# A change to a kernel

A Trainium2 kernel in raw Bass. Each change is traced through the code before it is run; then its result is given, and at the end why.

## The inputs

From the reference program:

~~~python
kernel_name = 'mk_xattn_ffn_d2_seqx_r8_7f0c51'
~~~

The reference program's inputs, by name, type and shape:

~~~text
x: float32 [32, 128, 128]
ctx_1024: float32 [32, 77, 128]
mask_1x1xSxS2_ik0: int32 [1, 1, 128, 77]
L0_xattn_wq: float32 [1024, 128]
L0_xattn_wk: float32 [256, 128]
L0_xattn_wv: float32 [256, 128]
L0_xattn_wo: float32 [128, 1024]
L0_xattn_q_norm_w: float32 [64]
L0_xattn_k_norm_w: float32 [64]
L0_ffn_wg: float32 [8, 128]
L0_ffn_w1: float32 [8, 256, 128]
L0_ffn_w3: float32 [8, 256, 128]
L0_ffn_w2: float32 [8, 128, 256]
L1_xattn_w_q: float32 [128, 128]
L1_xattn_w_k: float32 [128, 128]
L1_xattn_w_v: float32 [128, 128]
L1_xattn_w_o: float32 [128, 128]
L1_ffn_wqkv: float32 [2, 128, 1536]
L1_ffn_q_scale: float32 [2, 64]
L1_ffn_k_scale: float32 [2, 64]
L1_ffn_wo: float32 [2, 512, 128]
L1_ffn_ln_g: float32 [2, 128]
L1_ffn_ln_b: float32 [2, 128]
L1_ffn_w1: float32 [2, 128, 682]
L1_ffn_b1: float32 [2, 682]
L1_ffn_w2: float32 [2, 341, 128]
L1_ffn_b2: float32 [2, 128]
~~~

## The kernel

This version passes the check below. Parts that the changes do not touch are left out, as marked.

~~~python
from contextlib import ExitStack
import numpy as np
import concourse.bass as bass
from concourse import mybir
F32 = mybir.dt.float32
F32R = mybir.dt.float32r
BF16 = mybir.dt.bfloat16
I32 = mybir.dt.int32
U32 = mybir.dt.uint32
ALU = mybir.AluOpType
ACT = mybir.ActivationFunctionType
AX = mybir.AxisListType
NB = 32
T = 128
D = 128
SK = 77
H0, HK0, DH0 = 16, 4, 64
NE, INTER = 8, 256
# ... lines 19 to 24 left out
GB = 4
# ... lines 26 to 31 left out
SEG = 2
NBS = NB // SEG
TB = NBS * T // 128
ROOM = NBS * T + 128
NT = TB * 2 + NE
YROWS = NT * 128
ZROWS = (NE * ROOM + 128 + 2047) // 2048 * 2048
class It:
    def __init__(self, i, phase, n, unroll, part):
        self.i, self.phase, self.n, self.unroll, self.part = i, phase, n, unroll, part
        self.static = type(i) is int
    def b(self, lag):
        if self.static and not 0 <= self.i - lag < self.n:
            return None
        return self.i - lag
    def m(self, lag, size):
        return (self.phase - lag) % size
    def seen(self, lag):
        return not self.static or self.i >= lag
    def upto(self, lag, base=0):
        last = min(self.i - lag, self.n - 1) if self.static else self.i - lag
        return last + base + 1
def pipeline(eng, n, lags, unroll, body, parts=None, between=None):
    assert lags % unroll == 0 and (n - lags) % unroll == 0
    ends = (parts or []) + [n]
    for i in range(lags):
        body(It(i, i % unroll, n, unroll, 0))
    for part, end in enumerate(ends):
        first = lags if part == 0 else ends[part - 1]
        assert (end - first) % unroll == 0
        if part > 0 and between is not None:
            between(part - 1)
        with eng.Fori(first, end - unroll + 1, unroll) as r:
            for u in range(unroll):
                body(It(r + u, u, n, unroll, part))
    for i in range(n, n + lags):
        body(It(i, i % unroll, n, unroll, len(ends) - 1))
    if between is not None:
        between(len(ends) - 1)
def past(b):
    return type(b) is not int or b >= 0
# ... lines 73 to 76 left out
def program(nc, out, x_in, ctx_in, mask_in, wq0_in, wkv0_in, wo0_in, nrm0_in, wg_in, w1e_in, w3e_in, w2e_in,
            l1_in, wqkv_in, qks_in, wol_in, lng_in, w1l_in, b1l_in, w2l_in,
            ident_in, band_in, rot_in, keyi_in, head_in):
    with ExitStack() as ctx:
# ... lines 81 to 84 left out
        def at(name, shape, dt=F32):
            size = 2 if dt == BF16 else 4
            for n in shape[1:]:
                size *= n
            t = nc.alloc_sbuf_tensor_at(name, shape, dt, offset=room[0])
            room[0] += (size + 31) // 32 * 32
            assert room[0] <= nc.sbuf_usable_end, name
            return t
        R = [ctx.enter_context(nc.psum_tensor(f"slot{i}", [128, 2, 512], F32)) for i in range(4)]
        def bank(k):
            return R[k // 2][:, k % 2, :]
        X = at("X", [128, NB, D])
# ... lines 97 to 100 left out
        ident = at("ident", [128, 128])
# ... lines 102 to 109 left out
        keyi = at("keyi", [128, GB, NE])
# ... lines 111 to 114 left out
        expert = at("expert", [128, NE])
        region = at("region", [128, NE])
        steps = at("steps", [128, NBS])
# ... lines 118 to 124 stand in the diff
        r_["id"] = at("r_id", [128, NB, 2])
        r_["oh"] = at("r_oh", [128, 4, 2, NE])
        r_["M"] = at("r_M", [128, 4, NE], BF16)
        r_["Ms"] = at("r_Ms", [128, SEG, NE], BF16)
        r_["red"] = at("r_red", [128, NE])
        r_["pf"] = at("r_pf", [128, 4, NE])
        r_["t"] = at("r_t", [128, 4, 2, NE])
        r_["pr"] = at("r_pr", [128, NB, 2])
        r_["ps"] = at("r_ps", [128, 4, 2], U32)
        r_["pos"] = at("r_pos", [128, NB, 2], U32)
        r_["dl"] = at("r_dl", [128, NB])
        r_["w"] = at("r_w", [128, 2, NB])
        r_["dn"] = at("r_dn", [128, NB])
        h_ = {}
        h_["gt"] = at("h_gt", [128, NE, NBS])
# ... lines 140 to 142 left out
        h_["ge"] = at("h_ge", [128, NT, NE])
        h_["et"] = at("h_et", [128, NT])
        h_["gn"] = at("h_gn", [128, NT, NE])
        h_["st"] = at("h_st", [128, NT])
        h_["of"] = at("h_of", [128, NT])
        h_["ba"] = at("h_ba", [128, NT])
        table = {}
        h_["dx"] = at("h_dx", [128, SEG, NE])
        h_["eq"] = at("h_eq", [128, 2 * NBS, NE])
        h_["sh"] = at("h_sh", [128, 2 * NBS])
        for n in ("expert", "read"):
            table[n] = at("t_" + n, [128, SEG * NT], I32)
# ... lines 155 to 163 left out
        stage = at("stage", [128, 2, 2048])
# ... lines 165 to 219 left out
        c_ = {}
# ... lines 221 to 257 left out
        f["xn"] = at("f_xn", [128, GB, 128])
# ... lines 259 to 263 left out
        xs = [nc.dram_tensor(f"routed{h}", (ZROWS, D), F32, kind="Internal").ap() for h in range(SEG)]
        ys = nc.dram_tensor("answers", (SEG * YROWS, D), F32, kind="Internal").ap()
        made = {}
        def S(name):
            if name not in made:
                made[name] = sem(name)
            return made[name]
        def load(e):
            def laid(dst, src, done):
                names = "abcd"[:len(dst.shape) - 1]
                e.dma_start(dst[:].rearrange(f"p {' '.join(names)} -> p ({' '.join(names)})"), src).then_inc(S(done), 16)
            half = NB // 2 * D
            e.dma_start(stage[:, 0, 0:1024], wq0_in).then_inc(S("stage0_in"), 16)
            e.dma_start(stage[:, 1, 0:512], wkv0_in).then_inc(S("stage1_in"), 16)
            e.dma_start(X[:, 0:NB // 2, :], x_in[:, 0:half].rearrange("p (b d) -> p b d", d=D)).then_inc(S("x0_in"), 16)
            for dst, src in ((ident, ident_in), (band, band_in), (mask, mask_in), (nrm0, nrm0_in), (wg, wg_in)):
                laid(dst, src, "const_in")
            laid(ctx_sb, ctx_in, "ctx_in")
            e.dma_start(X[:, NB // 2:NB, :], x_in[:, half:2 * half].rearrange("p (b d) -> p b d", d=D)).then_inc(S("x1_in"), 16)
            for dst, src in ((wo0, wo0_in), (head, head_in), (keyi, keyi_in), (l1, l1_in), (wol, wol_in), (w2l, w2l_in),
                             (lng, lng_in), (b1l, b1l_in), (rot, rot_in), (qks, qks_in), (w2e, w2e_in)):
# ... lines 285 to 295 stand in the diff
        def split_act(e):
            for n, (dst, w) in enumerate(((wq0[0][:], 1024), (wkv0[0][:], 512))):
                e.wait_ge(S(f"stage{n}_in"), 16)
                e.activation(dst, stage[:, n, 0:w], ACT.Copy).then_inc(S("high"), 1)
            e.wait_ge(S("const_in"), 16 * N_CONST)
            e.activation(identb[:], ident[:], ACT.Copy).then_inc(S("high"), 1)
# ... lines 302 to 305 left out
        def staged_experts(n):
            return stage[:, n, :].rearrange("p (a b) -> p a b", b=INTER)
        def split_expert_act(e, n):
            e.wait_ge(S(f"stage{n}_in"), 32)
            e.activation(half_of_experts(w13[0], n), staged_experts(n), ACT.Copy).then_inc(S("high"), 1)
        def split_expert_dve(e, n):
            e.wait_ge(S("high"), 7 + n + 1)
            e.tensor_tensor(half_of_experts(w13[1], n), staged_experts(n), half_of_experts(w13[0], n).bitcast(F32),
                            ALU.subtract).then_inc(S("split"), 1)
        def split_dve(e):
# ... lines 316 to 322 left out
            for n, ((hi, lo), w) in enumerate(((wq0, 1024), (wkv0, 512))):
                e.wait_ge(S("high"), n + 1)
                e.tensor_tensor(lo[:], stage[:, n, 0:w], hi[:].bitcast(F32), ALU.subtract).then_inc(S("split"), 1)
# ... lines 326 to 334 left out
        def first_stats(e, n):
            b = n * ST
            e.wait_ge(S(f"x{2 * b // NB}_in"), 16)
            for u in range(ST):
                e.bn_stats(st[:, u, :], X[:, b + u, :]).then_inc(S("stat0"), 1)
# ... lines 340 to 367 left out
        A_PART = 24
        def a_tensor(e):
            e.wait_ge(S("split"), 2)
            e.wait_ge(S("const"), 4)
            e.wait_ge(S("counted"), 9)
            def logits(b):
                e.wait_ge(S("r_v"), count(b, 2, 4))
                e.matmul(R[1][:, 1, 128:128 + NE], r_["xT"][:], wg[:], start=True, stop=True).then_inc(S("r_p"), 1)
            def body(it):
                b = it.b(2)
                if b is not None:
# ... lines 379 to 384 left out
                    for c in range(8):
                        mm = e.transpose(R[1][:, c // 4, 128 * (c % 4):128 * (c % 4) + 128],
                                         a["q"][:, 128 * c:128 * c + 128], ident[:])
                    mm.then_inc(S("a_qT"), 1)
                b = it.b(1)
                if b is not None:
# ... lines 391 to 393 left out
                    if it.static:
# ... lines 395 to 406 left out
                if b is not None:
                    for half, slot in ((0, 2), (1, 3)):
# ... lines 409 to 415 left out
                        for c in range(8):
                            h = 8 * half + 4 * (c // 4) + 2 * (c % 2) + c // 2 % 2
                            mm = e.transpose(R[slot][0:SK, c // 4, 128 * (c % 4):128 * (c % 4) + 128], a["p"][:, h, :], ident[:])
# ... lines 419 to 426 left out
                b5 = it.b(5)
                if b5 is not None:
                    if it.seen(2):
                        e.wait_ge(S("a_qTe"), it.upto(2))
# ... lines 431 to 437 stand in the diff
                    e.wait_ge(S("a_kTe"), count(b))
                    for half, slot in ((0, 2), (1, 3)):
# ... lines 440 to 445 left out
                        if half == 1 and b5 is not None:
                            logits(b5)
# ... lines 448 to 452 left out
                if b5 is not None:
                    if b is None:
                        logits(b5)
                    if it.m(5, 4) == 3:
                        e.wait_ge(S("r_M"), count(b5))
                        e.wait_ge(S("r_Ms"), count(b5))
                        e.wait_ge(S("r_v"), count(b5, 4, 4))
                        e.matmul(R[1][:, 1, 160:192], upper[:], r_["M"][:].rearrange("p a b -> p (a b)"), start=True, stop=False)
                        for j in range(GB):
                            for k in range(j):
                                e.matmul(R[1][:, 1, 160 + NE * j:168 + NE * j], onesb[:], r_["M"][:, k, :], start=False, stop=False)
                            mm = e.matmul(R[1][:, 1, 160 + NE * j:168 + NE * j], onesb[:], r_["Ms"][:, it.part, :],
                                          start=False, stop=(j == GB - 1))
                        mm.then_inc(S("r_pf"), 4)
                b = it.b(3)
                if b is not None:
                    if b5 is not None:
                        e.wait_ge(S("r_v"), count(b5, 4, 4))
                        if it.m(5, 4) == 3:
                            e.wait_ge(S("r_ps"), count(b5))
                    if it.seen(1):
                        e.wait_ge(S("ac_v"), it.upto(1))
                    if it.static:
# ... lines 476 to 492 left out
                if b is not None:
                    e.wait_ge(S("ac_xn"), count(b))
                    e.transpose(R[0][:, 1, 384:512], a["xn"][:, it.m(0, 2), :], ident[:]).then_inc(S("ac_xTp"), 1)
                b = it.b(1)
                if b is not None:
                    e.wait_ge(S("a_k"), count(b, 3, 3))
                    for c in range(4):
                        mm = e.transpose(R[0][:, 1, SK * c:SK * c + SK],
                                         a["kn"][0:SK, c, :, :].rearrange("p a b -> p (a b)"), ident[0:SK, 0:SK])
                    mm.then_inc(S("a_pj"), 1)
                b = it.b(4)
                if b is not None:
                    if it.seen(1):
                        e.wait_ge(S("a_ev"), nth(it.upto(1), 3, 3))
                    if it.static:
# ... lines 508 to 513 left out
                if it.static and it.i == 3:
                    e.wait_ge(S("late_in"), 16 * N_LATE)
            def totals(h):
                e.wait_ge(S("ac_oTe"), (A_PART - 3 if h == 0 else NB))
# ... lines 518 to 524 stand in the diff
                if b is not None:
                    e.wait_ge(S("a_qT"), count(b))
                    e.activation(a["qT"][:].rearrange("p (a c) t -> p a (c t)", a=2), R[1][:], ACT.Copy).then_inc(S("a_qTe"), 1)
                b = it.b(1)
                if b is not None:
                    e.wait_ge(S("a_pj"), count(b, 1, 3))
                    if past(b - 1):
# ... lines 532 to 539 left out
                if b is not None:
                    e.wait_ge(S("a_pj"), count(b, 2, 3))
                    if past(b - 1):
# ... lines 543 to 545 left out
                    if past(b - 1):
# ... lines 547 to 561 left out
                if it.static and 2 <= it.i <= 3:
                    split_expert_act(e, it.i - 2)
            pipeline(e, NB, 8, 4, body, [A_PART])
# ... lines 565 to 575 left out
        def layernorm(e, src, dst, b, m):
            return e.tensor_scalar(dst[:, m:m + 1, :], rows(src, b), mv[:, bass.ds(b, 1), 0:1].rearrange("p a b -> p (a b)"),
                                   rs[:, bass.ds(b, 1)], ALU.subtract, ALU.mult)
        def a_vector(e):
            e.wait_ge(S("rs"), 1)
            def largest(b, it, half, slot):
                s = R[slot][:, :, 0:4 * SK].rearrange("p a (j k) -> p a j k", k=SK)
                h = slice(8 * half, 8 * half + 8)
                e.wait_ge(S(("ac_Sa", "ac_Sb")[half]), count(b))
                e.tensor_reduce(a["mx"][:, h], s, AX.X, ALU.max, negate=True).then_inc(S(("ac_mxa", "ac_mxb")[half]), 1)
                e.wait_ge(S("a_rq"), count(b))
                e.wait_ge(S(("ac_mxa", "ac_mxb")[half]), count(b))
                e.tensor_tensor(a["nm"][:, h], a["mx"][:, h], a["rq"][:, it.m(2, 2), h], ALU.mult)\
                    .then_inc(S(("a_nma", "a_nmb")[half]), 1)
            def step(b, n):
                return (b - 3) * 8 + 4 * n
            def chosen(b):
                e.wait_ge(S("r_v"), count(b, 4, 4))
                e.tensor_copy(r_["id"][:, bass.ds(b - 3, GB), :], r_["ix"][:, :, 0:2]).then_inc(S("r_g"), 4)
                e.tensor_tensor(r_["dl"][:, bass.ds(b - 3, GB)], r_["mx"][:, :, 1], r_["mx"][:, :, 0], ALU.subtract)\
                    .then_inc(S("r_dl"), 4)
                e.wait_ge(S("r_g"), step(b, 1))
                e.tensor_tensor(r_["oh"][:].rearrange("p a b k -> p (a b) k"),
                                r_["id"][:, bass.ds(b - 3, GB), :].rearrange("p a b -> p (a b)").unsqueeze(2).to_broadcast([128, 2 * GB, NE]),
                                expert[:].unsqueeze(1).to_broadcast([128, 2 * GB, NE]), ALU.is_equal).then_inc(S("r_g"), 4)
                e.wait_ge(S("r_g"), step(b, 2))
                e.tensor_tensor(r_["M"][:], r_["oh"][:, :, 0, :], r_["oh"][:, :, 1, :], ALU.add).then_inc(S("r_M"), 4)
            def places(b, h):
                e.wait_ge(S("r_pf"), count(b))
                e.tensor_tensor(r_["pf"][:], R[1][:, 1, 160:192].rearrange("p (a b) -> p a b", b=NE),
                                region[:].unsqueeze(1).to_broadcast([128, GB, NE]), ALU.add).then_inc(S("r_ps"), 4)
                e.tensor_reduce(r_["red"][:], r_["M"][:].rearrange("p a b -> p b a"), AX.X, ALU.add).then_inc(S("r_g"), 4)
                e.wait_ge(S("r_ps"), count(b))
                for k in range(2):
                    i = e.tensor_tensor(r_["t"][:, :, k, :], r_["oh"][:, :, k, :], r_["pf"][:], ALU.mult)
                i.then_inc(S("r_g"), 4)
                e.wait_ge(S("r_g"), step(b, 3))
                e.tensor_tensor(r_["Ms"][:, h, :], r_["Ms"][:, h, :], r_["red"][:], ALU.add).then_inc(S("r_Ms"), 4)
                e.wait_ge(S("r_g"), step(b, 4))
                e.tensor_reduce(r_["pr"][:, bass.ds(b - 3, GB), :], r_["t"][:], AX.X, ALU.add).then_inc(S("r_g"), 16)
                e.wait_ge(S("r_g"), step(b, 8))
                e.tensor_copy(r_["ps"][:], r_["pr"][:, bass.ds(b - 3, GB), :]).then_inc(S("r_at"), 4)
            def tables(h):
                w = h_
                n = slice(NT * h, NT * h + NT)
                e.wait_ge(S("r_n"), h + 1)
                e.tensor_tensor(w["gt"][:], R[1][:, 1, 192:192 + NE].unsqueeze(2).to_broadcast([128, NE, NBS]),
                                steps[:].unsqueeze(1).to_broadcast([128, NE, NBS]), ALU.is_gt).then_inc(S("r_nr"), 1)
                e.wait_ge(S("r_nr"), h + 1)
                e.tensor_reduce(w["nt"][:], w["gt"][:], AX.X, ALU.add).then_inc(S("h_"), 1)
# ... lines 626 to 628 left out
                e.tensor_reduce(w["cu"][:], w["cm"][:], AX.X, ALU.add).then_inc(S("h_"), 1)
                e.wait_ge(S("h_"), 9 * h + 3)
                e.tensor_tensor(w["ge"][:], tile[:].unsqueeze(2).to_broadcast([128, NT, NE]),
                                w["cu"][:].unsqueeze(1).to_broadcast([128, NT, NE]), ALU.is_ge).then_inc(S("h_"), 1)
                e.wait_ge(S("h_"), 9 * h + 4)
                e.tensor_reduce(w["et"][:], w["ge"][:], AX.X, ALU.add).then_inc(S("h_"), 1)
                e.tensor_tensor(w["gn"][:], w["ge"][:], w["nt"][:].unsqueeze(1).to_broadcast([128, NT, NE]), ALU.mult).then_inc(S("h_"), 1)
                e.wait_ge(S("h_"), 9 * h + 6)
                e.tensor_reduce(w["st"][:], w["gn"][:], AX.X, ALU.add).then_inc(S("h_"), 1)
                e.tensor_scalar(table["expert"][:, n], w["et"][:], float(NE - 1), None, ALU.min).then_inc(S("r_tab"), 1)
# ... lines 639 to 646 left out
                e.tensor_scalar(table["read"][:, n], w["ba"][:], float(NE * ROOM), None, ALU.min).then_inc(S("r_tab"), 1)
# ... lines 648 to 651 left out
            def answers(h):
                w = h_
                b = slice(NBS * h, NBS * h + NBS)
                flat2 = lambda t: t[:, b, :].rearrange("p a b -> p (a b)")
                e.wait_ge(S("h_dx"), 2 * h + 2)
                e.tensor_tensor(w["eq"][:], flat2(r_["id"]).unsqueeze(2).to_broadcast([128, 2 * NBS, NE]),
                                expert[:].unsqueeze(1).to_broadcast([128, 2 * NBS, NE]), ALU.is_equal).then_inc(S("r_w"), 1)
                e.wait_ge(S("r_w"), 4 * h + 1)
                e.tensor_tensor(w["eq"][:], w["eq"][:], w["dx"][:, h, :].unsqueeze(1).to_broadcast([128, 2 * NBS, NE]), ALU.mult)\
                    .then_inc(S("r_w"), 1)
                e.wait_ge(S("r_w"), 4 * h + 2)
                e.tensor_reduce(w["sh"][:], w["eq"][:], AX.X, ALU.add).then_inc(S("r_w"), 1)
                e.wait_ge(S("r_w"), 4 * h + 3)
                e.scalar_tensor_tensor(out=flat2(r_["pos"]), in0=w["sh"][:], scalar=float(h * YROWS), in1=flat2(r_["pr"]),
                                       op0=ALU.add, op1=ALU.add).then_inc(S("r_w"), 1)
            def sums(b, half):
                h = slice(8 * half, 8 * half + 8)
                e.wait_ge(S(("ac_expa", "ac_expb")[half]), count(b))
                e.tensor_reduce(a["sum"][:, h], a["p"][:, h, :], AX.X, ALU.add).then_inc(S("a_sum"), 1)
                e.wait_ge(S("a_sum"), count(b, 1 + 2 * half, 4))
                e.reciprocal(a["rc"][:, h], a["sum"][:, h]).then_inc(S("a_sum"), 1)
            def body(it):
                b = it.b(0)
                if b is not None:
                    layernorm(e, X, a["xn"], b, it.m(0, 2)).then_inc(S("ac_xn"), 1)
                b5 = it.b(5)
# ... lines 678 to 687 stand in the diff
                    e.tensor_copy(a["pT"][0:SK, 8:16, :].rearrange("p (a c) t -> p a (c t)", a=2), R[3][0:SK, :, :])\
                        .then_inc(S("ac_pTb"), 1)
                if b5 is not None:
                    e.wait_ge(S("r_p"), count(b5, 1, 2))
                    e.tensor_copy(r_["xT"][:], R[1][:, 1, 0:128]).then_inc(S("r_v"), 1)
                b = it.b(2)
                if b is not None:
                    largest(b, it, 0, 2)
                if b5 is not None:
                    e.wait_ge(S("r_p"), count(b5, 2, 2))
                    apart(e)
                    e.max(r_["mx"][:, m, :], R[1][:, 1, 128:128 + NE]).then_inc(S("r_v"), 1)
                    e.wait_ge(S("r_v"), count(b5, 3, 4))
                    apart(e)
                    e.max_index(r_["ix"][:, m, :], r_["mx"][:, m, :], R[1][:, 1, 128:128 + NE]).then_inc(S("r_v"), 1)
                    if m == 3:
                        chosen(b5)
                        places(b5, it.part)
                b = it.b(1)
                if b is not None:
                    e.wait_ge(S("a_k"), count(b, 1, 3))
                    e.tensor_reduce(a["ssk"][0:SK, :], a["sqk"][0:SK, :].rearrange("p (h d) -> p h d", d=DH0),
                                    AX.X, ALU.add).then_inc(S("a_var"), 1)
# ... lines 711 to 714 left out
                    e.tensor_reduce(a["ssq"][:], a["sq"][:].rearrange("p (h d) -> p h d", d=DH0), AX.X, ALU.add)\
                        .then_inc(S("a_var"), 1)
                b = it.b(2)
                if b is not None:
                    largest(b, it, 1, 3)
                b = it.b(1)
                if b is not None:
                    e.wait_ge(S("a_var"), count(b, 3, 4))
                    if past(b - 1):
# ... lines 724 to 747 left out
                if b4 is not None:
                    e.wait_ge(S("ac_wo"), count(b4))
                    e.tensor_tensor(rows(X, b4), rows(X, b4), R[0][:, 0:1, 0:128], ALU.add).then_inc(S("ac_add"), 1)
# ... lines 751 to 755 left out
                if b4 is not None:
                    e.wait_ge(S("ac_add"), count(b4))
                    apart(e)
                    e.bn_stats(st[:, 0, :], rows(X, b4)).then_inc(S("ac_bn"), 1)
                    stats_tail(e, b4, S("ac_bn"), S("ac_ag"), S("ac_ve"))
                if it.static and it.i < NB // ST:
                    if it.i >= 2:
                        split_expert_dve(e, it.i - 2)
                    if it.i < NB // ST - 1:
# ... lines 765 to 771 stand in the diff
            e.tensor_scalar(r_["w"][:, 0, :], r_["dn"][:], 1.0, None, ALU.add).then_inc(S("r_w"), 1)
            e.wait_ge(S("r_w"), 9)
# ... lines 774 to 782 left out
        def root(e, b):
            apart(e)
            return e.tensor_tensor(rs[:, bass.ds(b, 1)], mv[:, bass.ds(b, 1), 1:2].rearrange("p a b -> p (a b)"),
                                   nhalf[:, 0:1], ALU.pow)
        def scatter(e, it, j, lag):
            b = it.b(lag)
            if b is not None:
                e.wait_ge(S("r_at"), b + (GB - j))
# ... lines 791 to 803 stand in the diff
                    split_context(e, a, it, b)
                b = it.b(1)
                if b is not None:
                    e.wait_ge(S("a_ev"), count(b, 2, 3))
                    if past(b - 1):
# ... lines 809 to 813 left out
                    if past(b - 1):
# ... lines 815 to 824 left out
                if b is not None:
                    e.wait_ge(S("a_var"), count(b, 4, 4))
                    if past(b - 2):
# ... lines 828 to 833 left out
                if it.static and it.i < NB // ST - 1:
                    first_roots(e, it.i + 1)
# ... lines 836 to 842 stand in the diff
                e.wait_ge(S("a_pj"), count(it.i - 4, 2, 3))
            e.tensor_copy(t["c"][0][:, m:m + 1, :], rows(ctx_sb, b)).then_inc(S("ac_ch"), 1)
# ... lines 845 to 848 left out
        LAST = SEG * NT - 1
        def b_tensor(e):
            e.wait_ge(S("ac_add"), count(NB - 1))
            e.wait_ge(S("ac_xl"), count(NB - 1))
            e.wait_ge(S("a_kTe"), count(NB - 1))
# ... lines 854 to 859 stand in the diff
                    m = it.m(0, 4)
                    if past(b - 2):
                        e.wait_ge(S("b_xl"), count(b - 2))
                    e.wait_ge(S(f"b_x{m}"), 4 * (b - m) + 16)
                    e.transpose(bank(m % 2)[:, 0:128], t["x"][:, m, :], ident[:]).then_inc(S("b_T1"), 1)
# ... lines 865 to 871 stand in the diff
                    passes(e, bank(2 + q), [x[:, q, :] for x in t["xT"]],
                           [w[:, bass.ds(k, 1), :].rearrange("p a b -> p (a b)") for w in w13]).then_inc(S("b_H"), 1)
                b = it.b(2)
                if b is not None:
                    q = it.m(2, 2)
                    if past(b - 2):
                        e.wait_ge(S("b_gT"), count(b - 2))
                    e.wait_ge(S("b_g"), count(b))
                    for c in range(2):
                        mm = e.transpose(bank(4 + q)[:, 128 * c:128 * c + 128], t["g"][:, q, 128 * c:128 * c + 128], ident[:])
                    mm.then_inc(S("b_T2"), 1)
# ... lines 883 to 889 stand in the diff
                    for c in range(2):
# ... lines 891 to 897 stand in the diff
                b = it.b(0)
                if b is not None:
                    q = it.m(0, 2)
                    e.wait_ge(S("b_T1"), count(b))
                    if past(b - 2):
# ... lines 903 to 910 left out
                if b is not None:
                    q = it.m(2, 2)
                    if past(b - 2):
# ... lines 914 to 916 left out
            pipeline(e, SEG * NT, 4, 4, body)
        def b_vector(e):
            t = g_
            def body(it):
# ... lines 921 to 927 left out
                if b is not None:
                    q = it.m(1, 2)
                    if past(b - 2):
# ... lines 931 to 934 left out
                if b is not None:
                    m = it.m(3, 4)
                    e.wait_ge(S("b_Y"), count(b))
                    if past(b - 4):
                        e.wait_ge(S(f"b_out{m}"), 4 * (b - m))
                    e.tensor_copy(t["y"][:, m, :], bank(6 + m % 2)[:, 0:128]).then_inc(S("b_ye"), 1)
            pipeline(e, SEG * NT, 4, 4, body)
        def b_sync(e):
            t = g_
            def body(it):
                b = it.b(0)
                if b is not None:
                    m = it.m(0, 4)
                    k = e.value_load(table["read"][0:1, bass.ds(b, 1)], min_val=0, max_val=NE * ROOM)
                    if past(b - 4):
                        e.wait_ge(S("b_T1"), count(b - 4))
                    e.dma_start(t["x"][:, m, :], xs[it.part][bass.ds(k, 128), :]).then_inc(S(f"b_x{m}"), 16)
                b = it.b(8)
                if b is not None:
                    m = it.m(8, 4)
                    e.wait_ge(S("b_ye"), count(b))
                    e.dma_start(ys[bass.ds(b * 128, 128), :], t["y"][:, m, :]).then_inc(S(f"b_out{m}"), 16)
            def routed(h):
                if h < SEG:
                    e.wait_ge(S("r_tab"), 3 * h + 3)
                    for j in range(GB):
                        e.wait_ge(S(f"r_sc{j}"), 32 * (NBS // GB) * (h + 1))
            def between(part):
                if part + 1 < SEG:
                    routed(part + 1)
            routed(0)
            pipeline(e, SEG * NT, 8, 4, body, [NT], between)
        d_weights = ((0, slice(0, 1536), wqkv[0], 48), (1, slice(0, 1536), wqkv[1], 48),
                     (0, slice(0, 2 * HID), w1l[0], 64), (0, slice(2 * HID, 4 * HID), w1l[1], 64))
        def split_layers_act(e, n):
            half, cols, (hi, _), value = d_weights[n]
            e.wait_ge(S(f"stage{half}_in"), value)
            e.activation(hi[:], stage[:, half, cols], ACT.Copy).then_inc(S("high"), 1)
        def split_layers_dve(e, n):
            half, cols, (hi, lo), _ = d_weights[n]
            e.wait_ge(S("high"), 9 + n + 1)
            e.tensor_tensor(lo[:], stage[:, half, cols], hi[:].bitcast(F32), ALU.subtract).then_inc(S("split"), 1)
        def c_tensor(e):
            t = c_
# ... lines 979 to 981 left out
            def body(it):
                for half, slot in ((0, 2), (1, 3)):
                    b = it.b(5)
                    if b is not None:
# ... lines 986 to 992 left out
                        for k in range(8):
                            mm = e.transpose(R[1][0:SK, k // 4, 128 * (k % 4):128 * (k % 4) + 128],
                                             t["p"][:, it.m(5, 2), 8 * half + k, :], ident[:])
# ... lines 996 to 1048 left out
                if b is not None:
                    e.wait_ge(S("ac_xn"), count(b, base=NB))
                    e.transpose(R[0][:, 1, 128:256], t["xn"][:, it.m(2, 2), :], ident[:]).then_inc(S("ac_xTp"), 1)
# ... lines 1052 to 1057 left out
        def c_scalar(e):
            t = c_
# ... lines 1060 to 1062 left out
            def body(it):
# ... lines 1064 to 1086 left out
                if it.static and 0 <= it.i <= 3:
                    split_layers_act(e, it.i)
            pipeline(e, NB, 8, 4, body)
        def c_vector(e):
            t = c_
# ... lines 1092 to 1094 left out
            def largest(b, half, slot):
                s = R[slot][:, :, 0:4 * SK].rearrange("p a (j k) -> p a j k", k=SK)
                e.wait_ge(S(("ac_Sa", "ac_Sb")[half]), count(b, base=NB))
                e.tensor_reduce(t["nm"][:, 8 * half:8 * half + 8], s, AX.X, ALU.max, negate=True)\
                    .then_inc(S(("ac_mxa", "ac_mxb")[half]), 1)
            def body(it):
                b = it.b(2)
# ... lines 1102 to 1107 stand in the diff
                    e.wait_ge(S(f"c_g{m}"), 8 * (b - m) + 32)
                    for k in range(2):
                        if k == 1:
                            e.wait_ge(S("c_mix"), count(b, 1, 2))
                        e.scalar_tensor_tensor(out=rows(X, b), in0=t["yg"][:, m, k:k + 1, :], scalar=r_["w"][:, k, bass.ds(b, 1)],
                                               in1=rows(X, b), op0=ALU.mult, op1=ALU.add).then_inc(S("c_mix"), 1)
                    e.wait_ge(S("c_mix"), count(b, 2, 2))
                    apart(e)
                    e.bn_stats(st[:, 1, :], rows(X, b)).then_inc(S("c_st"), 1)
                    e.wait_ge(S("c_st"), count(b, 1, 3))
                    apart(e)
# ... lines 1119 to 1128 stand in the diff
                    e.scalar_tensor_tensor(out=t["qT"][1][:, it.m(3, 2), :], in0=R[0][:, 0, 0:128], scalar=float(DH1) ** -0.5,
                                           in1=t["qT"][0][:, it.m(3, 2), :].bitcast(F32), op0=ALU.mult, op1=ALU.subtract)\
# ... lines 1131 to 1154 left out
                if b4 is not None:
                    e.tensor_tensor(rows(X, b4), rows(X, b4), R[0][:, 1:2, 256:384], ALU.add).then_inc(S("ac_add"), 1)
                if b4 is not None:
                    e.wait_ge(S("ac_add"), count(b4, base=NB))
                    apart(e)
                    e.bn_stats(st[:, 0, :], rows(X, b4)).then_inc(S("ac_bn"), 1)
                    stats_tail(e, b4, S("ac_bn"), S("ac_ag"), S("ac_ve"), base=NB)
                if it.static and 0 <= it.i <= 3:
                    split_layers_dve(e, it.i)
                if it.static and it.i in (1, 2):
# ... lines 1165 to 1167 left out
            pipeline(e, NB, 8, 4, body)
        def c_pool(e):
            e.wait_ge(S("r_w"), 8)
            for m in range(4):
                e.wait_ge(S(f"b_out{m}"), 16 * SEG * NT // 4)
            def body(it):
                b = it.b(0)
                if b is not None:
                    m = it.m(0, 4)
                    if past(b - 4):
                        e.wait_ge(S("c_mix"), count(b - 4, 2, 2))
                    apart(e)
                    e.tensor_copy(c_["gi"][:, m, :], r_["pos"][:, bass.ds(b, 1), :].rearrange("p a b -> p (a b)")).then_inc(S("c_gi"), 1)
                    e.wait_ge(S("c_gi"), count(b))
                    apart(e)
                    for k in range(2):
                        e.indirect_dma_start(c_["yg"][:, m, k, :], None, ys[:, :],
                                             bass.IndirectOffsetOnAxis(ap=c_["gi"][:, m, k:k + 1], axis=0)).then_inc(S(f"c_g{m}"), 16)
                b = it.b(1)
                if b is not None:
                    e.wait_ge(S("c_st"), count(b, 3, 3))
                    root(e, b).then_inc(S("c_rs"), 1)
                b = it.b(2)
                if b is not None:
                    m = it.m(2, 4)
                    if past(it.i - 6):
                        e.wait_ge(S("c_proj"), count(it.i - 6))
                    apart(e)
                    e.tensor_copy(c_["c"][:, m:m + 1, :], rows(ctx_sb, b)).then_inc(S("ac_ch"), 1)
# ... lines 1197 to 1200 left out
            pipeline(e, NB, 8, 4, body)
        def load_d(e):
            e.wait_ge(S("b_Y"), LAST + 1)
            e.dma_start(stage[:, 0, 0:1536], wqkv_in[:, 0:1536]).then_inc(S("stage0_in"), 16)
            e.dma_start(stage[:, 1, 0:1536], wqkv_in[:, 1536:3072]).then_inc(S("stage1_in"), 16)
            e.wait_ge(S("split"), 5)
            e.dma_start(stage[:, 0, 0:4 * HID], w1l_in).then_inc(S("stage0_in"), 16)
# ... lines 1208 to 1219 left out
        def da_tensor(e, l):
            t, B = d, NB * l
            da_start(e, l)
            e.wait_ge(S("split"), 8)
            e.wait_ge(S("d_con"), 7)
            def body(it):
                b = it.b(2)
                if b is not None:
                    x = [x[:, it.m(2, 2), :] for x in t["hT"]]
                    if past(b - 1):
                        e.wait_ge(S("d_rot"), count(b - 1, 3, 3, base=B))
                    if past(b - 1):
# ... lines 1232 to 1287 left out
                if b is not None:
                    e.wait_ge(S(f"d_z_{it.m(1, 4)}"), 8 * (b + B) + 32 - 8 * it.m(1, 4))
                    e.transpose(R[1][:, 0, 128:256], t["z"][:, it.m(1, 4), :], ident[:]).then_inc(S("d_zT"), 1)
# ... lines 1291 to 1344 left out
        def da_vector(e, l):
            t, B = d, NB * l
            da_start(e, l)
            def body(it):
# ... lines 1349 to 1355 left out
                    e.tensor_tensor(t["on"][:, it.m(5, 2), :].rearrange("p (a j k) -> p a j k", a=2, j=4), o[:, :, :, 0:64],
                                    rc.unsqueeze(3).to_broadcast([128, 2, 4, 64]), ALU.mult).then_inc(S("d_div"), 1)
                b = it.b(0)
                if b is not None and l == 0:
                    e.tensor_scalar(rows(Z, b), rows(X, b), mv[:, bass.ds(b, 1), 0:1].rearrange("p a b -> p (a b)"),
                                    rs[:, bass.ds(b, 1)], ALU.subtract, ALU.mult).then_inc(S("d_zn"), 1)
# ... lines 1362 to 1403 left out
                b5 = it.b(5)
                if b5 is not None:
                    e.wait_ge(S("d_wo"), count(b5, base=B))
                    e.tensor_tensor(rows(Z, b5), rows(Z, b5), R[1][:, 0:1, 0:128], ALU.add).then_inc(S("d_add"), 1)
# ... lines 1408 to 1432 left out
        def da_sync(e, l):
# ... lines 1434 to 1438 left out
            def body(it):
                b = it.b(0)
                if b is not None:
# ... lines 1442 to 1448 left out
                    e.dma_start(d["z"][:, m:m + 1, 0:64], Z[:, bass.ds(b, 1), 0:64]).then_inc(S(f"d_z_{m}"), 16)
                    e.dma_start(d["z"][1:128, m:m + 1, 64:128], Z[0:127, bass.ds(b, 1), 64:128]).then_inc(S(f"d_z_{m}"), 16)
                b = it.b(5)
                if b is not None:
                    s = S(f"d_h2_{it.m(5, 4)}")
                    e.wait_ge(S("d_add"), count(b, base=B))
                    e.dma_start(H2[:, bass.ds(b, 1), 0:64], Z[:, bass.ds(b, 1), 0:64]).then_inc(s, 16)
                    e.dma_start(H2[1:128, bass.ds(b, 1), 64:128], Z[0:127, bass.ds(b, 1), 64:128]).then_inc(s, 16)
# ... lines 1457 to 1533 left out
                            i = e.tensor_scalar(t["xn"][:, j:j + 1, :], rows(H2, bj),
                                                mv[:, bass.ds(bj, 1), 0:1].rearrange("p a b -> p (a b)"), rs[:, bass.ds(bj, 1)],
                                                ALU.subtract, ALU.mult)
# ... lines 1537 to 1562 left out
        def df_sync(e):
            def body(it):
                b = it.b(2)
                if b is not None:
                    m = it.m(2, 2)
                    e.wait_ge(S("f_o"), count(b))
                    e.dma_start(out[:, bass.ds(b * 512, 512)], f["o"][:, m, :]).then_inc(S(f"out{m}"), 16)
# ... lines 1570 to 1664 left out
def kernel(**inputs):
# ... lines 1666 to 1670 left out
    for name, value in laid.items():
        value = np.ascontiguousarray(value)
        arrays["in_" + name] = value
        args[name + "_in"] = nc.dram_tensor("in_" + name, value.shape, mybir.dt.from_np(value.dtype), kind="ExternalInput").ap()
# ... lines 1675 to 1678 left out
~~~

## The check

Each version is built for the chip and then run in the instruction-level simulator with its race detector on. The run must end, and the outputs must be finite and agree with the reference within bounds. A version can fail by a data race, a semaphore race, a deadlock, NaN or inf, wrong values, a read of memory that it has not written, or a refusal by the build. The simulator fills memory that was never written with NaN and refuses most reads of bytes that still belong to an earlier tile. The race detector takes semaphore waits and drains, with what follows from them, as order. Queue order serves between TensorE's matmuls and transposes, except in the row-tile case below; on another engine it does not order a compute instruction's write after an earlier compute instruction's read, whatever the distance. It also counts as data races, when nothing orders them, two engines on one PSUM bank and 32-partition quadrant, reads included; two matmuls from different row tiles of one tiling mode into one bank and quadrant; and two Pool instructions in which different Q7 cores both read or both write the same 16 partitions, the cores being counted from each operand's start partition. A wait on an engine's compute instruction covers its earlier compute instructions. Most reads of SBUF or PSUM bytes last written under another tensor's name are refused, padding included.

## Change 1, to the kernel above

~~~diff
--- before.py
+++ after.py
@@ -118,7 +118,7 @@
         order = at("order", [128, NE, NE])
         tile = at("tile", [128, NT])
         r_ = {}
-        r_["xn"] = at("r_xn", [128, 4, 128])
+        r_["xn"] = at("r_xn", [128, 2 * GB, 128])
         r_["xT"] = at("r_xT", [128, 128])
         r_["mx"] = at("r_mx", [128, 4, 8])
         r_["ix"] = at("r_ix", [128, 4, 8], U32)
@@ -285,11 +285,10 @@
                 laid(dst, src, "late_in")
             e.wait_ge(S("zeros"), 1)
             nothing = zero[:].unsqueeze(1).to_broadcast([128, ZROWS // 512, 512])
+            for n, src in enumerate((w1e_in, w3e_in)):
+                e.wait_ge(S("split"), n + 1)
+                e.dma_start(stage[:, n, :], src).then_inc(S(f"stage{n}_in"), 16)
             for h in range(SEG):
-                if h == 1:
-                    for n, src in enumerate((w1e_in, w3e_in)):
-                        e.wait_ge(S("split"), n + 1)
-                        e.dma_start(stage[:, n, :], src).then_inc(S(f"stage{n}_in"), 16)
                 e.dma_start(xs[h].rearrange("(p r) d -> p (r d)", p=128).rearrange("p (r d) -> p r d", d=512), nothing)\
                     .then_inc(S(f"cleared{h}"), 16)
         N_CONST, N_LATE = 5, 11
@@ -431,7 +430,7 @@
                     if it.static and it.seen(4):
                         e.wait_ge(S("ac_oTe"), it.upto(4))
                     e.wait_ge(S("r_v"), count(b5, 1, 4))
-                    e.transpose(R[1][:, 1, 0:128], r_["xn"][:, it.m(5, 4), :], ident[:]).then_inc(S("r_p"), 1)
+                    e.transpose(R[1][:, 1, 0:128], r_["xn"][:, it.m(5, 8), :], ident[:]).then_inc(S("r_p"), 1)
                 b = it.b(2)
                 if b is not None:
                     e.wait_ge(S("a_qTe"), count(b))
@@ -518,7 +517,7 @@
                 e.wait_ge(S("r_Ms"), 4 + NBS * (h + 1))
                 e.matmul(R[1][:, 1, 192:192 + NE], onesb[:], r_["Ms"][:, h, :], start=True, stop=True).then_inc(S("r_n"), 1)
                 e.wait_ge(S("r_nr"), h + 1)
-            pipeline(e, NB, 8, 4, body, [A_PART], totals)
+            pipeline(e, NB, 8, 8, body, [A_PART], totals)
         def a_scalar(e):
             def body(it):
                 b = it.b(2)
@@ -678,10 +677,10 @@
                 if b5 is not None:
                     m = it.m(5, 4)
                     e.wait_ge(S("ac_rs"), count(b5))
-                    if past(b5 - 4):
-                        e.wait_ge(S(f"r_sc{m}"), 8 * (b5 - m))
+                    if past(b5 - 8):
+                        e.wait_ge(S(f"r_sc{m}"), 8 * (b5 - m) - 32)
                     apart(e)
-                    layernorm(e, X, r_["xn"], b5, m).then_inc(S("r_v"), 1)
+                    layernorm(e, X, r_["xn"], b5, it.m(5, 8)).then_inc(S("r_v"), 1)
                 b = it.b(3)
                 if b is not None:
                     e.wait_ge(S("ac_PTb"), count(b))
@@ -765,7 +764,7 @@
                         first_stats(e, it.i + 1)
                     else:
                         e.wait_ge(S("rs"), NB // ST)
-            pipeline(e, NB, 8, 4, body, [A_PART], tables)
+            pipeline(e, NB, 16, 8, body, [A_PART], tables)
             for h in range(SEG):
                 answers(h)
             e.wait_ge(S("r_ex"), 1)
@@ -791,13 +790,15 @@
                 apart(e)
                 for k in range(2):
                     e.indirect_dma_start(xs[it.part][:, :], bass.IndirectOffsetOnAxis(ap=r_["ps"][:, j, k:k + 1], axis=0),
-                                         r_["xn"][:, j, :], None).then_inc(S(f"r_sc{j}"), 16)
+                                         r_["xn"][:, it.m(lag, 8), :], None).then_inc(S(f"r_sc{j}"), 16)
         def a_pool(e):
             e.wait_ge(S("ctx_in"), 16)
             def body(it):
-                if it.phase > 0:
-                    scatter(e, it, it.phase - 1, 9)
-                if it.phase == 3:
+                if it.static and it.i == 7:
+                    e.wait_ge(S("cleared0"), 16)
+                if it.phase % 4 > 0:
+                    scatter(e, it, it.phase % 4 - 1, 9)
+                if it.phase % 4 == 3:
                     scatter(e, it, 3, 8)
                 b = it.b(0)
                 if b is not None:
@@ -836,7 +837,7 @@
             def cleared(h):
                 if h == 0:
                     e.wait_ge(S("cleared1"), 16)
-            pipeline(e, NB, 8, 4, body, [A_PART], cleared)
+            pipeline(e, NB, 8, 8, body, [A_PART], cleared)
         def split_context(e, t, it, b):
             m = it.m(0, 4)
             if past(it.i - 4):
@@ -854,6 +855,7 @@
             e.wait_ge(S("ac_expb"), count(NB - 1))
             e.wait_ge(S("split"), 4)
             t = g_
+            expert_of = [e.alloc_register(f"expert_of{j}") for j in range(8)]
             def body(it):
                 b = it.b(0)
                 if b is not None:
@@ -865,7 +867,9 @@
                 b = it.b(1)
                 if b is not None:
                     q = it.m(1, 2)
-                    k = e.value_load(table["expert"][0:1, bass.ds(b, 1)], min_val=0, max_val=NE - 1)
+                    if it.m(1, 4) == 0:
+                        e.load(expert_of[it.m(1, 8):it.m(1, 8) + 4], table["expert"][0:1, bass.ds(b, 4)])
+                    k = e.snap(expert_of[it.m(1, 8)], min_val=0, max_val=NE - 1)
                     if past(b - 2):
                         e.wait_ge(S("b_g"), count(b - 2))
                     e.wait_ge(S("b_xl"), count(b))
@@ -883,7 +887,7 @@
                 b = it.b(3)
                 if b is not None:
                     q = it.m(3, 2)
-                    k = e.value_load(table["expert"][0:1, bass.ds(b, 1)], min_val=0, max_val=NE - 1)
+                    k = e.snap(expert_of[it.m(3, 8)], min_val=0, max_val=NE - 1)
                     if past(b - 2):
                         e.wait_ge(S("b_ye"), count(b - 2))
                     e.wait_ge(S("b_gT"), count(b))
@@ -891,7 +895,7 @@
                         mm = e.matmul(bank(6 + q)[:, 0:128], t["gT"][:, q, c, :], w2e[:, bass.ds(2 * k + c, 1), :].rearrange("p a b -> p (a b)"),
                                       start=(c == 0), stop=(c == 1))
                     mm.then_inc(S("b_Y"), 1)
-            pipeline(e, SEG * NT, 4, 4, body)
+            pipeline(e, SEG * NT, 8, 8, body)
         def b_scalar(e):
             t = g_
             def body(it):
@@ -1102,6 +1106,10 @@
                 if b is not None:
                     e.wait_ge(S("c_rs"), count(b))
                     layernorm(e, X, t["xn"], b, it.m(2, 2)).then_inc(S("ac_xn"), 1)
+                b = it.b(4)
+                if b is not None:
+                    largest(b, 0, 2)
+                    largest(b, 1, 3)
                 b = it.b(1)
                 if b is not None:
                     m = it.m(1, 4)
@@ -1119,10 +1127,6 @@
                     e.bn_aggr(agg[:, 1, :], st[:, 1, :]).then_inc(S("c_st"), 1)
                     e.wait_ge(S("c_st"), count(b, 2, 3))
                     e.tensor_tensor(rows(mv, b), agg[:, 1:2, :], eps[:, 1:2, :], ALU.add).then_inc(S("c_st"), 1)
-                b = it.b(4)
-                if b is not None:
-                    largest(b, 0, 2)
-                    largest(b, 1, 3)
                 b = it.b(3)
                 if b is not None:
                     e.wait_ge(S("ac_v"), count(b, base=NB))
~~~

### Trace

1. The hunks, in order.
- H1: `r_["xn"]` grows from 4 to 8 slots.
- H2: `load` moves the w1e/w3e DMAs into `stage` (`split`, `stage{n}_in`) ahead of both clearing DMAs (`cleared{h}`, `xs[h]`).
- H3: the `a_tensor` transpose reads `r_["xn"]` slot `it.m(5, 8)`.
- H4: `a_tensor` unroll 4 to 8.
- H5: `a_vector` waits `r_sc{m}` at `8 * (b5 - m) - 32` under `past(b5 - 8)` and writes slot `it.m(5, 8)`.
- H6: `a_vector` pipeline lags 16, unroll 8.
- H7: `scatter` reads slot `it.m(lag, 8)`; `a_pool` gains a `cleared0` wait at trip 7; phases are taken modulo 4.
- H8: `a_pool` unroll 4 to 8.
- H9 to H11: eight registers `expert_of`; one `e.load` of 4 values from `table["expert"]` replaces two `value_load`s; `snap` reads them.
- H12: `b_tensor` lags 8, unroll 8.
- H13, H14: `largest` in `c_vector` moves ahead of the lag-1 block (`ac_Sa/b`, `ac_mxa/b`, `R[2]`, `R[3]`).

2. H1: growth is 4 × 128 × 4 = 2048 bytes a partition. The other allocations are left out, so no total can be formed against `sbuf_usable_end`.

3. Pipeline asserts. `a_tensor`, `a_pool`: 8 % 8, (32 − 8) % 8, parts 8 to 24 and 24 to 32, all multiples of 8. `a_vector`: lags 16, parts 16 to 24 and 24 to 32, each `Fori` one trip (`Fori(16, 17, 8)`, `Fori(24, 25, 8)`). `b_tensor`: TB = 16, NT = 40, n = 80, (80 − 8) % 8 = 0. All asserts hold. The phase is now `i % 8`, and `it.m(x, 4)` and `it.m(x, 2)` keep their values.

4. H6, why lags 16? With lags 8 the dynamic trip i = 8 has b5 = 3, `past` is true for a register, and the value would be 8·0 − 32. With lags 16 the first b5 inside a `Fori` is 11, m = 3, value 8·8 − 32 = 32. Static trips b5 = 3..7 skip the wait. The epilogue runs i = 32..47; `it.b` returns None past 31 + lag. Static trips 8..15 now reach the static blocks: `it.i < NB // ST`; `split_expert_dve` is paired with Act's trips 2..3 and `split` totals 4, so `NB // ST` = 4 and trips 8..15 add nothing. The `ac_rs` wait for b5 is unchanged. `it.part` is 0 for i < 24 and 1 after, as before.

5. H3, H5, H7, slot agreement. Writer: slot (i − 5) % 8 = b5 % 8. TensorE reads the same after `wait_ge(S("r_v"), count(b5, 1, 4))`. Pool: lag 9 at phase % 4 = 1, 2, 3 gives b = i − 9, j = b % 4; i = 9: b 0, j 0, slot 0; i = 13: b 4, j 0, slot (5 − 9) % 8 = 4; i = 15 lag 8: b 7, j 3, slot 7. Last: i = 39 gives b 30 and b 31, slots 6 and 7. Reader and writer slots match, behind `r_at`.

6. H5, slot reuse. Each tile adds 2 × 16 = 32 to `r_sc{m}`. Slot b5 % 8 was last read by the scatter of b5 − 8. Scatters through that tile total 32·((b5 − 8 − m)/4 + 1) = 8(b5 − m) − 32. b5 = 8: 32; b5 = 21: m 1, 128 (tiles 1, 5, 9, 13); b5 = 31: 192. The count is right in total.

7. Can other increments meet that value? The scatter of tile b5 − 4 uses the same semaphore. At b5 = 8 the wait is `r_sc0 >= 32`. Tile 0 scatters at Pool trip 9, tile 4 at Pool trip 13. Tile 4 needs `r_at >= b + (GB - j)` = 8, which VectorE gives in `places(7)` at trip 12, one trip before the wait at trip 13. So by semaphores on `r_at` alone, tile 4's two DMAs may be issued while tile 0's are in flight. In the old code tile 4's scatter lay behind VectorE's wait `r_sc0 >= 32` at b5 = 4, so no mixing was possible. The Trainium skill, "DMA: Bandwidth & Descriptors", states that a later DMA's early completions can fill the count of a shared semaphore before the earlier one has landed.

8. Does Pool's program order keep tile 4's scatter behind VectorE's wait? Pool trip 13 scatters at the top of the body. Before it, Pool trip 12 waits `a_ev` for b = 11 (lag 1) and `a_var` at `count(b, 4, 4)`, whose lag is left out. VectorE raises `a_var` for b at lag 1, after the b5 block of the same trip. To lie behind VectorE trip 13, Pool trip 12 would need `a_var` of b = 12, that is lag 0; but Pool trip 12 itself feeds the key path (`a_k`) that VectorE's lag-1 block waits on, and the printed line `past(b - 2)` follows the lag-1 block. The most Pool trip 12 can have waited for is VectorE trip 12, or work of TensorE trip 12. Nothing printed puts it behind VectorE trip 13's wait. `apart(e)` is not printed; nothing shown waits on `r_sc{j}` inside `scatter`. So the wait at 32 can be met by a mix of tile 0's and tile 4's increments.

9. The index buffer. `r_["ps"]` is still single: `e.tensor_copy(r_["ps"][:], ...)` in `places(7)` at trip 12 overwrites the indices that scatters 0..3 use as offsets. Old code: by b5 = 7 VectorE had waited `r_sc0..3 >= 32` at b5 = 4..7, which ordered the overwrite. New code: b5 = 4..7 skip the wait, the first `r_sc` wait being at b5 = 8, trip 13. Is there an indirect order? Pool issues scatters 0..3 in trips 9..11 (2 and 3 at the top of trip 11). VectorE trip 12 waits `ac_rs` for b5 = 7 at its top; Pool makes that root from the lag-4 statistics of VectorE trip 11, probably at lag 5 in Pool trip 12 or late in trip 11 (lines left out). That orders issue, not DMA completion. Only `r_sc{j}` marks the scatter complete, and it is not waited before the write. The detector counts semaphore waits and drains; the offset operand is a read by the DMA. The write of `r_["ps"]` in trip 12 is thus unordered against those reads, on every schedule, and comes before the trip-13 wait of step 7. Whether descriptor generation counts as finished with a later Pool increment, the Trainium skill does not say.

10. H2, H7. `split` 1 and 2 come from `split_dve`, needing only the first stage loads; no cycle with the clearing. `stage{n}_in` still reaches 32. `cleared0` at trip 7 precedes the first scatter at trip 9; `cleared1` stays in `cleared(0)` after trip 23.

11. H9 to H12. Lag-1 load at b % 4 = 0 fills registers 0..3 or 4..7. Lag 3 reads register (b − 2) % 8: at the load for b = 4 the lag-3 tile is 2, in the other half. The last load reads 76..79 of 80. The load at b = 40 follows `b_xl`/`b_T1` of tile 39 only, but `table["expert"][:, 40:80]` is written before `ac_add` of tile 31, which `b_tensor` waits at entry. The first load follows the same wait.

12. H13, H14. `largest(b)` at lag 4 now precedes the gather mix; it waits `ac_Sa/b` from TensorE, whose lines are left out. No cycle shows in the printed lines.

13. Weighing. The loosened wait in H5 removes the only order on two things. The `r_["ps"]` overwrite at VectorE trip 12 against scatters 0..3 is first and does not depend on timing. The shared `r_sc0` count follows at Pool and VectorE trip 13 and stands second. The forecast is a data race on `r_["ps"]`, with a semaphore race as the alternative.

Verdict before the run: it fails with a data race (chance of passing: 17 in 100).

### Result

The version failed with a data race.

~~~text
RaceCondition: Single-core race (core 0)
WRITE(r_ps_85) without proper synchronization with prior op READ(r_ps_85) that updates r_sc0 to 16, but this WRITE only waited on r_sc0 >= 0.
Prior Instruction I-8359 :  PL DMACopy out=[dt.float32@routed0_set:[[128, 18432], [1, 128]]] in=[dt.float32@r_xn_73_set:[[1024, 128], [1, 128]], dt.uint32@r_ps_85_set:[[8, 128], [1, 1]], R[Pool_last_index_8357]] queue=qPoolDynamic mode=Copy oob_is_err=True cce_op=AluOpType.bypass single_packet=False ant_dge_precooked=False  update:S[r_sc0]+=16
Current Instruction I-3920 : DVE TensorCopy out=[dt.uint32@r_ps_85_set:[[8, 128], [1, 8]]] in=[dt.float32@r_pr_84_set+8:[[64, 128], [1, 8]]]  update:S[r_at]+=4
~~~

## Trying a fix

Step 9 found it: I-3920 is the `r_["ps"]` copy in `places(7)`, I-8359 the first scatter of tile 0, which brings `r_sc0` to 16; H5 skips VectorE's waits for b5 = 4..7, hence `r_sc0 >= 0`. A wait before the copy also cures step 7.

~~~diff
--- before.py
+++ after.py
@@ -614,4 +614,7 @@
                 e.tensor_reduce(r_["pr"][:, bass.ds(b - 3, GB), :], r_["t"][:], AX.X, ALU.add).then_inc(S("r_g"), 16)
                 e.wait_ge(S("r_g"), step(b, 8))
+                if past(b - 7):
+                    for j in range(GB):
+                        e.wait_ge(S(f"r_sc{j}"), 8 * (b - 3))
                 e.tensor_copy(r_["ps"][:], r_["pr"][:, bass.ds(b - 3, GB), :]).then_inc(S("r_at"), 4)
             def tables(h):
~~~

At b = 7 each `r_sc{j}` must reach 32, at b = 31 224: all scatters of the earlier groups. Later increments need the `r_at` given after this wait, so no count mixes, and `r_["xn"]` keeps eight slots. The old code waited for tile 3 in the same VectorE trip 12, so a deadlock is unlikely. The moved `largest` and the unrolled `b_tensor` have not been proven by a full run and remain the main risk. Chance of passing: 77 in 100.

The patched version passed the check.

The run confirms that the wait before the `r_["ps"]` copy closes the reported race; the patched version was not run on a chip. It cures the fault by order. It gives up part of the change's slack: group 4..7's indices wait for tiles 0..3's scatters, so the `r_sc{m}` wait of H5 is already met when reached. The shared count of step 7 was never reported, so that cure rests on the code.

## Why change 1 failed

The check's rule decides: between a DMA's read and a later VectorE write of the same bytes it takes only semaphore waits and drains, with what follows from them, as order, and an indirect DMA reads its offsets too. Before the change, `wait_ge(S(f"r_sc{m}"), 8 * (b5 - m))` guarded `r_["xn"]` and `r_["ps"]` together; only the first was deepened.

Offsets overwritten before use would scatter rows to the wrong places, but harm on a chip is not settled.

The trace in hindsight. Step 9 decided it, with the right pair, trip 12 and cause. Step 11 is false twice. "written before `ac_add` of tile 31": `tables(1)` runs after the whole pipeline, past trip 47, while that `ac_add` comes inside the pipeline. "of tile 39 only": the load for b = 40 is at trip 41, behind the `b_x0` wait for tile 40, whose DMA follows `routed(1)` and `r_tab >= 6`; that closes it. The result settles step 9's doubt for the detector: no later Pool increment ordered the write. Steps 2, 4 (`NB // ST` = 4), 8, 10 (what `split` 1 and 2 need), 12 and step 9's `ac_rs` lag rested on left-out lines. The semaphore race of steps 7 and 8 was not run alone; in the patched version tile 4's increments come after the new wait has counted tile 0's.

To carry over. When a buffer is deepened and its reuse wait is moved later, list every other operand of the DMAs that the wait covered, offset tables included, and check that each is deepened too or still waited for before its next write.
